# A change to a kernel

A Trainium2 kernel in Tile for eight cores. Each change is traced through the code before it is run; then its result is given, and at the end why.

## The inputs

From the reference program:

~~~python
kernel_name = 'mk_sandwich_d1_jaxref_r4_0c3b91'
_drawn_inputs = setup_float32
def setup_float32(seed: int=0):
    np.random.seed(seed)
    _w = jnp.asarray
    def _L0_attn_setup():
        import jax, jax.numpy as jnp
        import numpy as np
        D_MODEL = 256
        H = 16
        DH = D_MODEL // H
        WIN = 7
        PAD = WIN // 2
        B, L = (2, 1024)
        key = jax.random.key(0)
        ks = jax.random.split(key, 12)
        s = lambda k, shape: jax.random.normal(k, shape, dtype=jnp.float32) * 0.02
        return {'x': jax.random.normal(ks[0], (B, L, D_MODEL), dtype=jnp.float32), 'wq': s(ks[1], (D_MODEL, D_MODEL)), 'wk': s(ks[2], (D_MODEL, D_MODEL)), 'wv': s(ks[3], (D_MODEL, D_MODEL)), 'wo': s(ks[4], (D_MODEL, D_MODEL)), 'bo': s(ks[5], (D_MODEL,)), 'cw1': s(ks[6], (H, 32, 1)), 'cb1': s(ks[7], (H, 32)), 'cw2': s(ks[8], (H, 32, 32)), 'cb2': s(ks[9], (H, 32)), 'cw3': s(ks[10], (H, 1, 32)), 'cb3': s(ks[11], (H, 1))}
    _L0_attn_in = _L0_attn_setup()
    def _L0_ffn_setup():
        import jax, jax.numpy as jnp
        import numpy as np
        B, T, D, H, E = (4, 512, 256, 512, 8)
        TOP_K = int(E * 0.25)
        key = jax.random.key(0)
        ks = jax.random.split(key, 6)
        x = jax.random.normal(ks[0], (B, T, D), dtype=jnp.float32)
        gate = jax.random.normal(ks[1], (D, E), dtype=jnp.float32)
        W1 = jax.random.normal(ks[2], (E, D, H), dtype=jnp.float32) * D ** (-0.5)
        b1 = jnp.zeros((E, H), dtype=jnp.float32)
        W2 = jax.random.normal(ks[3], (E, H, D), dtype=jnp.float32) * H ** (-0.5)
        b2 = jnp.zeros((E, D), dtype=jnp.float32)
        return {'x': x, 'gate': gate, 'W1': W1, 'b1': b1, 'W2': W2, 'b2': b2}
    _L0_ffn_in = _L0_ffn_setup()
    _d = {'L0_attn_x': _L0_attn_in['x'], 'L0_attn_wq': _L0_attn_in['wq'], 'L0_attn_wk': _L0_attn_in['wk'], 'L0_attn_wv': _L0_attn_in['wv'], 'L0_attn_wo': _L0_attn_in['wo'], 'L0_attn_bo': _L0_attn_in['bo'], 'L0_attn_cw1': _L0_attn_in['cw1'], 'L0_attn_cb1': _L0_attn_in['cb1'], 'L0_attn_cw2': _L0_attn_in['cw2'], 'L0_attn_cb2': _L0_attn_in['cb2'], 'L0_attn_cw3': _L0_attn_in['cw3'], 'L0_attn_cb3': _L0_attn_in['cb3'], 'L0_ffn_gate': _L0_ffn_in['gate'], 'L0_ffn_W1': _L0_ffn_in['W1'], 'L0_ffn_b1': _L0_ffn_in['b1'], 'L0_ffn_W2': _L0_ffn_in['W2'], 'L0_ffn_b2': _L0_ffn_in['b2']}
    _x0 = _d['L0_attn_x']
    _d['L0_attn_x'] = jax.random.normal(jax.random.fold_in(jax.random.key(0), 1), (4, 1024, 256), dtype=_x0.dtype)
    del _x0
    return _d
def setup_float32(seed=0):
    import zlib
    import numpy as np
    out = dict(_drawn_inputs(seed))
    spreads = {'L0_ffn_b1': (0.0, 0.1), 'L0_ffn_b2': (0.0, 0.1)}
    factors = {'L0_attn_cw1': 26.175,
     'L0_attn_cb1': 64.0,
     'L0_attn_cw2': 21.86,
     'L0_attn_cb2': 53.43,
     'L0_attn_cw3': 23.31,
     'L0_attn_cb3': 8.0}
    for name, (base, spread) in spreads.items():
        noise = np.random.default_rng([zlib.crc32(name.encode()), seed]).standard_normal(out[name].shape)
        drawn = base * np.exp(spread * noise) if base else spread * noise
        out[name] = jnp.asarray(drawn.astype(out[name].dtype))
    for name, factor in factors.items():
        out[name] = (out[name] * factor).astype(out[name].dtype)
    return out
def setup_inputs():
    return {k: jnp.asarray(v).astype(jnp.bfloat16) for k, v in setup_float32(0).items()}
~~~

## The kernel

This version passes the check below.

~~~python
import numpy as np
import ml_dtypes
import concourse.bass as bass
import concourse.tile as tile
from concourse import mybir
from concourse.libnrt import PhysicalAddress, get_dma_mask_from_physical, logical_to_physical_core_id
F32 = mybir.dt.float32
BF16 = mybir.dt.bfloat16
F16 = mybir.dt.float16
ALU = mybir.AluOpType
ACT = mybir.ActivationFunctionType
AX = mybir.AxisListType
W = 7
TOK = 512
HT = 256
KW = HT + 6
D = 256
E = 8
HID = 512
DSC = 1024.0
def input_shard_spec():
    return {}
def _consts():
    r = np.arange(112)
    rw, rh = r // 16, r % 16
    sel = np.zeros((112, W, 2, 128), np.float32)
    for w in range(W):
        for c in range(2):
            for ch in range(128):
                sel[w * 16 + c * 8 + ch // 16, w, c, ch] = 1.0
    sel = sel.reshape(112, W * 2 * 128)
    same = DSC * (rh[:, None] == rh[None, :]).astype(np.float32)
    wmask = (rw[:, None] == np.arange(W)[None, :]).astype(np.float32)
    rep = (np.arange(16)[:, None] == rh[None, :]).astype(np.float32)
    bones = (np.arange(128)[:, None] // 16 == np.arange(8)[None, :]).astype(np.float32)
    ident = np.eye(128, dtype=np.float32)
    halo = np.ones((8, 12), np.float32)
    for r_ in range(8):
        halo[r_, 0:3] = r_ % 2
        halo[r_, 9:12] = 1 - r_ % 2
    pos = np.broadcast_to(np.linspace(0, 1, W, dtype=np.float32)[None], (128, W))
    parts = (("pos", pos), ("wmask", wmask), ("rep", rep), ("same", same), ("same_eps", same * 1e-9))
    cf = np.zeros((128, sum(a.shape[1] for _, a in parts)), np.float32)
    o = {}
    k = 0
    for nm, a in parts:
        cf[: a.shape[0], k : k + a.shape[1]] = a
        o[nm] = (k, a.shape[1])
        k += a.shape[1]
    return sel, np.concatenate([ident, bones], 1), cf, o, halo
def kernel(tc, ins, outs):
    nc = tc.nc
    out = outs[0]
    x, wq, wk, wv, wo, bo = (ins["L0_attn_" + n] for n in ("x", "wq", "wk", "wv", "wo", "bo"))
    cw1, cb1, cw2, cb2, cw3, cb3 = (ins["L0_attn_" + n] for n in ("cw1", "cb1", "cw2", "cb2", "cw3", "cb3"))
    gate, W1, b1, W2, b2 = (ins["L0_ffn_" + n] for n in ("gate", "W1", "b1", "W2", "b2"))
    xf = x.rearrange("b l d -> (b l) d")
    of = out.rearrange("b l d -> (b l) d")
    sel_np, idb_np, cf_np, cfo, halo_np = _consts()
    sel_d = nc.inline_tensor(sel_np.astype(np.float16), name="c_sel")
    idb_d = nc.inline_tensor(idb_np.astype(ml_dtypes.bfloat16), name="c_idb")
    cf_d = nc.inline_tensor(cf_np, name="c_cf")
    halo_d = nc.inline_tensor(halo_np, name="c_halo")
    pid = nc.sync.partition_id()
    from contextlib import ExitStack
    with ExitStack() as ctx:
        cst = ctx.enter_context(tc.tile_pool(name="cst", bufs=1))
        wrk = ctx.enter_context(tc.tile_pool(name="wrk", bufs=2))
        ps = ctx.enter_context(tc.tile_pool(name="ps", bufs=2, space=bass.MemoryType.PSUM))
        pacc = ctx.enter_context(tc.tile_pool(name="pacc", bufs=1, space=bass.MemoryType.PSUM))
        ms = ExitStack()
        ms.enter_context(tc.manual_schedule())
        nc.scalar.preload_act_table_set("natural_log_exp_and_others")
        idb = cst.tile([128, 136], BF16, name="idb")
        nc.scalar.dma_start(idb[:], idb_d[:, :])
        wn = [cst.tile([128, 2, D], BF16, name=f"wn{i}") for i in range(4)]
        for i, w_ in ((1, wk), (0, wq)):
            nc.scalar.dma_start(wn[i][:], w_.rearrange("(m p) i -> p m i", p=128))
        cft = cst.tile([128, cf_np.shape[1]], F32, name="cft")
        nc.scalar.dma_start(cft[:], cf_d[:, :])
        x_h = [cst.tile([128, 2, D], BF16, name=f"x_{h}") for h in range(2)]
        xh = cst.tile([12, D], BF16, name="xh")
        hstart = (pid // 2) * 1024 + 512 - (pid % 2) * 3
        nc.sync.dma_start(x_h[0][:], xf[bass.ds(pid * TOK, HT), :].rearrange("(t p) d -> p t d", p=128))
        nc.sync.dma_start(xh[3:9, :], xf[bass.ds(pid * TOK + HT - 3, 6), :])
        nc.sync.dma_start(xh[0:3, :], xf[bass.ds(hstart, 3), :])
        nc.sync.dma_start(xh[9:12, :], xf[bass.ds(hstart, 3), :])
        hm = cst.tile([12, 1], F32, name="hm")
        nc.sync.dma_start(hm[:], halo_d[bass.ds(pid, 1), :].rearrange("a b -> b a"))
        def cf(nm, p=128):
            k, n = cfo[nm]
            return cft[0:p, k : k + n]
        nc.sync.dma_start(x_h[1][:], xf[bass.ds(pid * TOK + HT, HT), :].rearrange("(t p) d -> p t d", p=128))
        nc.sync.dma_start(wn[2][:], wv.rearrange("(m p) i -> p m i", p=128))
        nc.sync.dma_start(wn[3][:], wo.rearrange("(m p) i -> p m i", p=128))
        sel = cst.tile([112, W * 2, 128], F16, name="sel")
        nc.sync.dma_start(sel[:], sel_d[:, :].rearrange("p (a b) -> p a b", b=128))
        gate_sb = cst.tile([128, 2, E], BF16, name="gate_sb")
        nc.sync.dma_start(gate_sb[:], gate.rearrange("(k p) e -> p k e", p=128))
        b1b = cst.tile([32, 128], BF16, name="b1b")
        nc.sync.dma_start(b1b[:], b1.rearrange("e (m p) -> (e m) p", p=128))
        b2_sb = cst.tile([8, D], BF16, name="b2_sb")
        nc.sync.dma_start(b2_sb[:], b2[:, :])
        w1s = [cst.tile([128, 2, HID], BF16, name=f"w1_{e}") for e in range(E)]
        w2s = [cst.tile([128, 4, D], BF16, name=f"w2_{e}") for e in range(E)]
        for e in range(E):
            nc.sync.dma_start(w1s[e][:], W1[e].rearrange("(k p) h -> p k h", p=128))
            nc.sync.dma_start(w2s[e][:], W2[e].rearrange("(k p) d -> p k d", p=128))
        bd = cst.tile([128, 4, 4, 32], BF16, name="bd")
        nc.gpsimd.memset(bd[:], 0.0)
        w3 = cst.tile([128, 64], BF16, name="w3")
        nc.gpsimd.memset(w3[:], 0.0)
        cw2b = cst.tile([128, 4, 32], BF16, name="cw2b")
        nc.gpsimd.dma_start(cw2b[:], cw2.rearrange("(g a) j i -> (a j) g i", g=4))
        cv = cst.tile([16, 128], BF16, name="cv")
        nc.gpsimd.dma_start(cv[0:4, :], cw1.rearrange("(g a) i o -> g (a i o)", g=4))
        nc.gpsimd.dma_start(cv[4:8, :], cb1.rearrange("(g a) i -> g (a i)", g=4))
        nc.gpsimd.dma_start(cv[8:12, :], cb2.rearrange("(g a) i -> g (a i)", g=4))
        nc.gpsimd.dma_start(cv[12:16, :], cw3.rearrange("(g a) o i -> g (a o i)", g=4))
        cb3b = cst.tile([16, 1], BF16, name="cb3b")
        with nc.allow_non_contiguous_dma("tiny conn bias"):
            nc.gpsimd.dma_start(cb3b[:], cb3[:, :])
        bo_sb = cst.tile([1, D], BF16, name="bo_sb")
        nc.gpsimd.dma_start(bo_sb[:], bo.rearrange("(a d) -> a d", a=1))
        c16 = cst.tile([128, 136], F16, name="c16")
        id16 = c16[:, 0:128]
        bones = c16[:, 128:136]
        idf = cst.tile([128, 128], F32, name="idf")
        identf = idf[:]
        dum = cst.tile([128, 512], F16, name="dum")
        nc.vector.memset(dum[:], 0.0)
        ones = cst.tile([1, 128], F16, name="ones")
        nc.vector.memset(ones[:], 1.0)
        onec = cst.tile([128, 1], BF16, name="onec")
        nc.vector.memset(onec[:], 1.0)
        epst = cst.tile([128, 1], F32, name="epst")
        nc.vector.memset(epst[:], 1e-5)
        nc.vector.tensor_copy(c16[:], idb[:])
        def warm(n, cols, tag="y"):
            pool = pacc if tag in ("y", "s") else ps
            d_ = pool.tile([128, 512], F32, name="dmy", tag=tag)
            for _ in range(n):
                nc.tensor.matmul(d_[:, 0:cols], dum[:, 0:128], dum[:, 0:cols], start=True, stop=True)
        def rstd_of(var, n, nm):
            l = wrk.tile([128, n], F32, name="ln_" + nm, tag=f"ln_t{n}", bufs=3)
            nc.scalar.activation(l[:], var, ACT.Ln, bias=epst[:])
            r = wrk.tile([128, n], F32, name="rs_" + nm, tag=f"rs_t{n}", bufs=4)
            nc.scalar.activation(r[:], l[:], ACT.Exp, scale=-0.5)
            return r
        st = cst.tile([128, 5, 6], F32, name="st")
        mvA = cst.tile([128, 3, 2], F32, name="mvA")
        mvB = cst.tile([128, 2, 2], F32, name="mvB")
        nc.vector.memset(mvA[:, 2, :], 1.0)
        xnT = [cst.tile([128, 2, KW], F16, name=f"xnT{h}") for h in range(2)]
        xn = [cst.tile([128, 2, D], F16, name=f"xn{h}") for h in range(2)]
        xnh = cst.tile([12, D], F16, name="xnh")
        mn = cst.tile([128, 4], F32, name="mn")
        nb = cst.tile([128, 2], F32, name="nb")
        def ln1A():
            for t in range(2):
                nc.vector.bn_stats(st[:, t], x_h[0][:, t])
            nc.vector.bn_aggr(mvA[:, 0], st[:, 0])
            nc.vector.bn_stats(st[0:12, 4], xh[:])
            nc.vector.bn_aggr(mvA[:, 1], st[:, 1])
            nc.vector.bn_aggr(mvA[0:12, 2], st[0:12, 4])
            rs = rstd_of(mvA[:, :, 1], 3, "l10")
            nc.gpsimd.tensor_scalar(mn[:, 0:2], mvA[:, 0:2, 0], -1.0, None, ALU.mult)
            yield
            for t in range(2):
                nc.vector.tensor_scalar(xn[0][:, t], x_h[0][:, t], mvA[:, t, 0:1], rs[:, t : t + 1], ALU.subtract, ALU.mult)
            nc.vector.tensor_tensor(rs[0:12, 2:3], rs[0:12, 2:3], hm[:], ALU.mult)
            nc.vector.tensor_scalar(xnh[:], xh[:], mvA[0:12, 2, 0:1], rs[0:12, 2:3], ALU.subtract, ALU.mult)
            yield
            px = [ps.tile([128, HT], F16, name="px", tag=("f1", "f2")[k]) for k in range(2)]
            pxh = ps.tile([128, 2, 16], F16, name="pxh", tag="e")
            for t in range(2):
                for k in range(2):
                    nc.tensor.transpose(px[k][:, t * 128 : (t + 1) * 128], xn[0][:, t, k * 128 : (k + 1) * 128], id16)
            for k in range(2):
                nc.tensor.transpose(pxh[:, k, 0:12], xnh[:, k * 128 : (k + 1) * 128], id16[0:12, 0:12])
            nc.vector.tensor_copy(xnT[0][:, 0, 3 : 3 + HT], px[0][:])
            nc.scalar.copy(xnT[0][:, 1, 3 : 3 + HT], px[1][:])
            nc.vector.tensor_copy(xnT[0][:, :, 0:3], pxh[:, :, 0:3])
            nc.vector.tensor_copy(xnT[0][:, :, 3 + HT :], pxh[:, :, 6:9])
            nc.vector.tensor_copy(xnT[1][:, :, 0:3], pxh[:, :, 3:6])
            nc.vector.tensor_copy(xnT[1][:, :, 3 + HT :], pxh[:, :, 9:12])
            yield
        def ln1B():
            for t in range(2):
                nc.vector.bn_stats(st[:, 2 + t], x_h[1][:, t])
            for t in range(2):
                nc.vector.bn_aggr(mvB[:, t], st[:, 2 + t])
            nc.gpsimd.tensor_scalar(mn[:, 2:4], mvB[:, :, 0], -1.0, None, ALU.mult)
            yield
            rs = rstd_of(mvB[:, :, 1], 2, "l11")
            nc.gpsimd.tensor_tensor(nb[:], mn[:, 2:4], rs[:], ALU.mult)
            yield
            for t in range(2):
                nc.scalar.activation(xn[1][:, t], x_h[1][:, t], ACT.Identity, scale=rs[:, t : t + 1], bias=nb[:, t : t + 1])
                yield
            px = ps.tile([128, 2, HT], F16, name="px", tag="f1")
            for t in range(2):
                for k in range(2):
                    nc.tensor.transpose(px[:, k, t * 128 : (t + 1) * 128], xn[1][:, t, k * 128 : (k + 1) * 128], id16)
            nc.scalar.copy(xnT[1][:, :, 3 : 3 + HT], px[:])
            yield
        wT = cst.tile([128, 3, 2, D], BF16, name="wT")
        woT = cst.tile([128, 2, D], F16, name="woT")
        def wtrans(i):
            pt = ps.tile([128, 2, D], BF16, name="pt", tag="f2")
            for m in range(2):
                for k in range(2):
                    nc.tensor.transpose(pt[:, k, m * 128 : (m + 1) * 128], wn[i][:, m, k * 128 : (k + 1) * 128], idb[:, 0:128])
            return pt
        qT = [cst.tile([128, 2, HT], F16, name=f"qT{h}") for h in range(2)]
        kT = [cst.tile([128, 2, KW], F16, name=f"kT{h}") for h in range(2)]
        kT1 = [cst.tile([128, 2, KW], F16, name=f"kT1{h}") for h in range(2)]
        vT = [cst.tile([128, 2, KW], F16, name=f"vT{h}") for h in range(2)]
        vT1 = [cst.tile([128, 2, KW], F16, name=f"vT1{h}") for h in range(2)]
        def qkv(h):
            def kv(i, dst, dst1):
                for m in range(2):
                    pk = ps.tile([128, KW], F32, name="pk", tag="f1" if h or m == 0 else "f2")
                    for k in range(2):
                        nc.tensor.matmul(pk[:], wT[:, i, k, m * 128 : (m + 1) * 128], xnT[h][:, k], start=(k == 0), stop=(k == 1))
                    if m or h or i == 2:
                        nc.scalar.copy(dst[:, m], pk[:])
                    else:
                        nc.vector.tensor_copy(dst[:, m], pk[:])
                nc.gpsimd.tensor_copy(dst1[:, :, 0 : KW - 1], dst[:, :, 1:KW])
            kv(1, kT[h], kT1[h])
            yield
            pq = ps.tile([128, 2, HT], F32, name="pq", tag="f1" if h else "e")
            for m in range(2):
                for k in range(2):
                    nc.tensor.matmul(pq[:, m], wT[:, 0, k, m * 128 : (m + 1) * 128], xnT[h][:, k, 3 : 3 + HT], start=(k == 0), stop=(k == 1))
            nc.scalar.copy(qT[h][:], pq[:])
            yield
            kv(2, vT[h], vT1[h])
            yield
        cn = {}
        lnc = cst.tile([112, 1], F32, name="lnc")
        Dm = cst.tile([112, 112], F16, name="Dm")
        def conn():
            pcv = ps.tile([128, 16], BF16, name="pcv", tag="f1")
            nc.tensor.transpose(pcv[:], cv[:], idb[0:16, 0:16])
            cvT = cst.tile([128, 4, 4], F32, name="cvT")
            nc.vector.tensor_copy(cvT[:], pcv[:].rearrange("p (a b) -> p a b", a=4))
            for a in range(4):
                nc.gpsimd.tensor_copy(bd[32 * a : 32 * a + 32, :, a, :], cw2b[32 * a : 32 * a + 32])
            h1 = cst.tile([128, 4, W], F32, name="h1")
            nc.gpsimd.tensor_tensor(h1[:], cvT[:, 0].unsqueeze(2).to_broadcast([128, 4, W]), cf("pos").unsqueeze(1).to_broadcast([128, 4, W]), ALU.mult)
            nc.gpsimd.tensor_tensor(h1[:], h1[:], cvT[:, 1].unsqueeze(2).to_broadcast([128, 4, W]), ALU.add)
            for a in range(4):
                nc.gpsimd.tensor_copy(w3[32 * a : 32 * a + 32, a::20], cvT[32 * a : 32 * a + 32, 3])
            cb3f = cst.tile([16, 1], F32, name="cb3f")
            nc.gpsimd.tensor_copy(cb3f[:], cb3b[:])
            yield
            pbd = ps.tile([128, 4, 128], BF16, name="pbd", tag="e")
            for g in range(4):
                nc.tensor.transpose(pbd[:, g], bd[:, g].rearrange("p a b -> p (a b)"), idb[:, 0:128])
            h1b = cst.tile([128, 4, W], F16, name="h1b")
            nc.scalar.activation(h1b[:], h1[:], ACT.Gelu)
            yield
            bdT = cst.tile([128, 4, 128], BF16, name="bdT")
            nc.scalar.copy(bdT[:], pbd[:])
            yield
            ph = ps.tile([128, 4, W], F32, name="ph", tag="f1")
            for g in range(4):
                nc.tensor.matmul(ph[:, g], bdT[:, g], h1b[:, g], start=True, stop=True)
            h2 = cst.tile([128, 4, W], F32, name="h2")
            nc.vector.tensor_tensor(h2[:], ph[:], cvT[:, 2].unsqueeze(2).to_broadcast([128, 4, W]), ALU.add)
            h2b = cst.tile([128, 4, W], F16, name="h2b")
            nc.scalar.activation(h2b[:], h2[:], ACT.Gelu)
            nc.scalar.preload_act_table_set("natural_log_exp_and_others")
            yield
            pc = ps.tile([16, W], F32, name="pc", tag="f1")
            for g in range(4):
                nc.tensor.matmul(pc[:], w3[:, g * 16 : g * 16 + 16], h2b[:, g], start=(g == 0), stop=(g == 3))
            cc = cst.tile([16, W], F32, name="cc")
            nc.vector.tensor_scalar(cc[:], pc[:], cb3f[:], None, ALU.add)
            cm = cst.tile([16, 1], F32, name="cm")
            nc.vector.tensor_reduce(cm[:], cc[:], AX.X, ALU.max, negate=True)
            ce = cst.tile([16, W], F32, name="ce")
            cs = cst.tile([16, 1], F32, name="cs")
            nc.scalar.activation(ce[:], cc[:], ACT.Exp, bias=cm[:], accum_out=cs[:])
            cl = cst.tile([16, 1], F32, name="cl")
            nc.scalar.activation(cl[:], cs[:], ACT.Ln)
            yield
            lc = cst.tile([16, W], F32, name="lc")
            nc.vector.tensor_scalar(lc[:], cc[:], cm[:], cl[:], ALU.add, ALU.subtract)
            yield
            pcr = ps.tile([112, W], F32, name="pcr", tag="f1")
            nc.tensor.matmul(pcr[:], cf("rep", 16), lc[:], start=True, stop=True)
            cm7 = cst.tile([112, W], F32, name="cm7")
            nc.vector.tensor_tensor(cm7[:], pcr[:], cf("wmask", 112), ALU.mult)
            yield
            nc.vector.reduce_sum(lnc[:], cm7[:], axis=AX.X)
            cve = cst.tile([112, 1], F32, name="cve")
            nc.scalar.activation(cve[:], lnc[:], ACT.Exp)
            yield
            nc.vector.scalar_tensor_tensor(Dm[:], cf("same", 112), cve[:], cf("same_eps", 112), ALU.mult, ALU.add)
            yield
        b1T = cst.tile([128, 32], F32, name="b1T")
        boc = cst.tile([1, 2, D], F16, name="boc")
        def wo_prep():
            pws = ps.tile([128, 2], F32, name="pws", tag="f1")
            for k in range(2):
                for m in range(2):
                    nc.tensor.matmul(pws[:, k : k + 1], wn[3][:, m, k * 128 : (k + 1) * 128], onec[:], start=(m == 0), stop=(m == 1))
            pt = wtrans(3)
            bs = cst.tile([1, 1], F32, name="bs")
            nc.vector.reduce_sum(bs[:], bo_sb[:], axis=AX.X)
            ws = cst.tile([128, 2], F32, name="ws")
            nc.vector.tensor_scalar(ws[:], pws[:], -1.0 / D, None, ALU.mult)
            nc.vector.tensor_scalar(bs[:], bs[:], -1.0 / D, None, ALU.mult)
            for k in range(2):
                nc.vector.tensor_scalar(woT[:, k], pt[:, k], ws[:, k : k + 1], None, ALU.add)
            nc.vector.tensor_scalar(boc[:], bo_sb[:].unsqueeze(1).to_broadcast([1, 2, D]), bs[:], None, ALU.add)
            yield
            pb1 = ps.tile([128, 32], BF16, name="pb1", tag="f1")
            nc.tensor.transpose(pb1[:], b1b[:], idb[0:32, 0:32])
            nc.vector.tensor_copy(b1T[:], pb1[:])
            yield
        def shifted(a, a1, h, w):
            return a[h][:, :, w : w + HT] if w % 2 == 0 else a1[h][:, :, w - 1 : w - 1 + HT]
        x1 = [cst.tile([128, 2, D], F32, name=f"x1{h}") for h in range(2)]
        xn2T = [cst.tile([128, 2, HT], F16, name=f"xn2T{h}") for h in range(2)]
        G = [cst.tile([128, 2, E], F32, name=f"G{h}") for h in range(2)]
        gT = [cst.tile([8, HT], F16, name=f"gT{h}") for h in range(2)]
        def attn_scores(h, lag):
            pss = pacc.tile([128, 2, W, 16], F32, name="pss", tag="s")
            pend = []
            def mm(w, pr):
                for m in range(2):
                    for t in range(2):
                        nc.tensor.matmul(pss[:, t, w, m * 8 : m * 8 + 8], pr[:, m, t * 128 : (t + 1) * 128], bones, start=True, stop=True)
            for w in [0, 2, 4, 6, 1, 3, 5]:
                pr = wrk.tile([128, 2, HT], F16, name="pr", bufs=5)
                nc.vector.tensor_tensor(pr[:], qT[h][:], shifted(kT, kT1, h, w), ALU.mult)
                pend.append((w, pr))
                if len(pend) > lag:
                    mm(*pend.pop(0))
                yield
            while pend:
                mm(*pend.pop(0))
            yield
            mx = wrk.tile([128, 2, 16], F32, name="mx")
            nc.vector.tensor_reduce(mx[:], pss[:].rearrange("p t w h -> p t h w"), AX.X, ALU.max)
            sd = wrk.tile([128, 2, W, 16], F32, name="sd")
            for t in range(2):
                nc.vector.tensor_tensor(sd[:, t], pss[:, t], mx[:, t].unsqueeze(1).to_broadcast([128, W, 16]), ALU.subtract)
            cn["sd", h] = sd
            yield
        def softmax(h):
            sd = cn["sd", h]
            psT = ps.tile([112, HT], F32, name="psT", tag="e")
            for t in range(2):
                nc.tensor.transpose(psT[:, t * 128 : (t + 1) * 128], sd[:, t].rearrange("p w h -> p (w h)"), identf)
            eT = wrk.tile([112, HT], F16, name="eT")
            nc.scalar.activation(eT[:], psT[:], ACT.Exp, scale=0.25)
            yield
            pden = ps.tile([112, HT], F32, name="pden", tag="e")
            nc.tensor.matmul(pden[:], Dm[:], eT[:], start=True, stop=True)
            lnd = wrk.tile([112, HT], F32, name="lnd")
            nc.scalar.activation(lnd[:], pden[:], ACT.Ln, scale=1.0 / DSC)
            yield
            df = wrk.tile([112, HT], F32, name="df")
            nc.vector.scalar_tensor_tensor(df[:], psT[:], 0.25, lnd[:], ALU.mult, ALU.subtract)
            fT = wrk.tile([112, HT], F16, name="fT")
            nc.scalar.activation(fT[:], df[:], ACT.Exp, bias=lnc[:])
            cn["fT", h] = fT
            yield
        def attn_av(h, lag):
            fT = cn["fT", h]
            pav = pacc.tile([128, 2, HT], F32, name="pav", tag="y")
            pend = []
            order = [0, 2, 4, 6, 1, 3, 5]
            def mm(w, u):
                nc.tensor.matmul(pav[:], id16, u[:], start=(w == 0), stop=(w == 5))
            for i, w in enumerate(order):
                pe = ps.tile([128, 2, HT], F32, name="pe", tag="e" if h or i % 4 < 2 else "f2")
                for m in range(2):
                    nc.tensor.matmul(pe[:, m], sel[:, w * 2 + m], fT[:], start=True, stop=True)
                u = wrk.tile([128, 2, HT], F16, name="u", bufs=6)
                if i % 3 == 0 or (h == 0 and i % 2 == 0):
                    nc.vector.tensor_tensor(u[:], pe[:], shifted(vT, vT1, h, w), ALU.mult)
                else:
                    eb = wrk.tile([128, 2, HT], F16, name="eb", bufs=3)
                    nc.scalar.copy(eb[:], pe[:])
                    nc.vector.tensor_tensor(u[:], eb[:], shifted(vT, vT1, h, w), ALU.mult)
                pend.append((w, u))
                if len(pend) > lag:
                    mm(*pend.pop(0))
                yield
            while pend:
                mm(*pend.pop(0))
                if h:
                    yield
            py = [ps.tile([128, D], F32, name="py", tag="e") for t in range(2)]
            for t in range(2):
                nc.tensor.matmul(py[t][:], ones[:], boc[:, t], start=True, stop=False)
            av = wrk.tile([128, 2, HT], F16, name="av")
            nc.vector.tensor_copy(av[:, 0], pav[:, 0])
            nc.scalar.copy(av[:, 1], pav[:, 1])
            yield
            for t in range(2):
                for m in range(2):
                    nc.tensor.matmul(py[t][:], av[:, m, t * 128 : (t + 1) * 128], woT[:, m], start=False, stop=(m == 1))
            cn["py", h] = py
            yield
        def post(h):
            py = cn["py", h]
            r1, r2, v2 = [], [], []
            for t in range(2):
                v1 = wrk.tile([128, 2], F32, name="v1", bufs=4)
                s1 = wrk.tile([128, 6], F32, name="s1", bufs=4)
                nc.vector.bn_stats(s1[:], py[t][:])
                nc.vector.bn_aggr(v1[:], s1[:])
                r1.append(rstd_of(v1[:, 1:2], 1, "y1"))
            yield
            for t in range(2):
                nc.vector.scalar_tensor_tensor(x1[h][:, t], py[t][:], r1[t][:], x_h[h][:, t], ALU.mult, ALU.add)
                sq2 = wrk.tile([128, D], BF16, name="sq2", tag="sq", bufs=3)
                v2 = wrk.tile([128, 1], F32, name="v2", bufs=4)
                nc.scalar.activation(sq2[:], x1[h][:, t], ACT.Square, bias=mn[:, 2 * h + t : 2 * h + t + 1], accum_out=v2[:])
                l2 = wrk.tile([128, 1], F32, name="l2", bufs=4)
                nc.scalar.activation(l2[:], v2[:], ACT.Ln, scale=1.0 / D, bias=epst[:])
                r2.append(wrk.tile([128, 1], F32, name="r2", bufs=4))
                nc.scalar.activation(r2[t][:], l2[:], ACT.Exp, scale=-0.5)
            yield
            xn2 = wrk.tile([128, 2, D], F16, name="xn2")
            for t in range(2):
                nc.vector.tensor_scalar(xn2[:, t], x1[h][:, t], mn[:, 2 * h + t : 2 * h + t + 1], r2[t][:], ALU.add, ALU.mult)
            yield
            px2 = [ps.tile([128, HT], F16, name="px2", tag="e") for k in range(2)]
            for t in range(2):
                for k in range(2):
                    nc.tensor.transpose(px2[k][:, t * 128 : (t + 1) * 128], xn2[:, t, k * 128 : (k + 1) * 128], id16)
            nc.vector.tensor_copy(xn2T[h][:, 0], px2[0][:])
            nc.scalar.copy(xn2T[h][:, 1], px2[1][:])
            yield
        acc = [[cst.tile([128, D], F32, name=f"acc{h}{t}") for t in range(2)] for h in range(2)]
        def gating(h):
            plg = ps.tile([128, 2, E], F32, name="plg", tag="e")
            for t in range(2):
                for k in range(2):
                    nc.tensor.matmul(plg[:, t], xn2T[h][:, k, t * 128 : (t + 1) * 128], gate_sb[:, k], start=(k == 0), stop=(k == 1))
            yield
            sh = [128, 2, E]
            lg = wrk.tile(sh, F32, name="lg")
            nc.vector.tensor_copy(lg[:], plg[:])
            top = wrk.tile(sh, F32, name="top")
            for t in range(2):
                nc.vector.max(top[:, t], lg[:, t])
            lm = wrk.tile(sh, F32, name="lm")
            nc.vector.tensor_tensor(lm[:], lg[:], top[:, :, 0:1].to_broadcast(sh), ALU.subtract)
            le = wrk.tile(sh, F32, name="le")
            nc.scalar.activation(le[:], lm[:], ACT.Exp)
            msk = wrk.tile(sh, F32, name="msk")
            nc.vector.tensor_tensor(msk[:], lg[:], top[:, :, 1:2].to_broadcast(sh), ALU.is_ge)
            yield
            S = wrk.tile([128, 2], F32, name="S")
            nc.vector.reduce_sum(S[:], le[:], axis=AX.X)
            gm = wrk.tile(sh, F32, name="gm")
            nc.vector.tensor_tensor(gm[:], le[:], msk[:], ALU.mult)
            S2 = wrk.tile([128, 2], F32, name="S2")
            nc.vector.reduce_sum(S2[:], gm[:], axis=AX.X)
            nc.vector.scalar_tensor_tensor(S2[:], S[:], 1e-12, S2[:], ALU.mult, ALU.max)
            nc.vector.reciprocal(S2[:], S2[:])
            nc.vector.tensor_tensor(G[h][:], gm[:], S2[:].unsqueeze(2).to_broadcast(sh), ALU.mult)
            Gb = wrk.tile(sh, F16, name="Gb")
            nc.vector.tensor_copy(Gb[:], G[h][:])
            yield
            pgt = ps.tile([8, HT], F16, name="pgt", tag="e")
            for t in range(2):
                nc.tensor.transpose(pgt[:, t * 128 : (t + 1) * 128], Gb[:, t], id16)
            nc.vector.tensor_copy(gT[h][:], pgt[:])
            yield
            pb = ps.tile([128, 2, D], F32, name="pb", tag="e")
            for t in range(2):
                nc.tensor.matmul(pb[:, t], gT[h][:, t * 128 : (t + 1) * 128], b2_sb[:], start=True, stop=True)
            for t in range(2):
                nc.scalar.copy(acc[h][t][:], pb[:, t])
            yield
        hTs = {}
        def w1_unit(h, e, mm2):
            if mm2 == 0:
                hTs[h, e] = wrk.tile([128, 4, HT], BF16, name="hT", bufs=9)
            hT = hTs[h, e]
            p1 = ps.tile([128, 2, HT], F32, name="p1", tag="f1")
            for m_ in range(2):
                m = mm2 * 2 + m_
                for k in range(2):
                    nc.tensor.matmul(p1[:, m_], w1s[e][:, k, m * 128 : (m + 1) * 128], xn2T[h][:, k], start=(k == 0), stop=(k == 1))
            for m_ in range(2):
                m = mm2 * 2 + m_
                b = b1T[:, e * 4 + m : e * 4 + m + 1]
                if (m == 3 and e % 2 == 0) if h == 0 else m % 2:
                    nc.vector.tensor_scalar(hT[:, m], p1[:, m_], b, 0.0, ALU.add, ALU.max)
                else:
                    nc.scalar.activation(hT[:, m], p1[:, m_], ACT.Relu, bias=b)
        def w2_unit(h, e, t):
            p2 = ps.tile([128, D], F32, name="p2", tag="f2")
            for k in range(4):
                nc.tensor.matmul(p2[:], hTs[h, e][:, k, t * 128 : (t + 1) * 128], w2s[e][:, k], start=(k == 0), stop=(k == 3))
            nc.vector.scalar_tensor_tensor(acc[h][t][:], p2[:], G[h][:, t, e : e + 1], acc[h][t][:], ALU.mult, ALU.add)
        def ffn(h):
            T0 = tail(1, 0)
            if h == 0:
                for e in range(E + 3):
                    for i in range(2):
                        if e < E:
                            w1_unit(h, e, i)
                            yield
                        if e > 2:
                            w2_unit(h, e - 3, i)
                            yield
            else:
                for e in range(E):
                    for i in range(2):
                        w1_unit(h, e, i)
                        yield
                for t in range(2):
                    for e in range(E):
                        w2_unit(h, e, t)
                        if t == 1 and e in (1, 3):
                            next(T0)
                        yield
        fin = {}
        def tail(h, t):
            s_ = wrk.tile([128, 6], F32, name="s3", bufs=4)
            v_ = wrk.tile([128, 2], F32, name="v3", bufs=4)
            nc.vector.bn_stats(s_[:], acc[h][t][:])
            nc.vector.bn_aggr(v_[:], s_[:])
            r_ = rstd_of(v_[:, 1:2], 1, "y2")
            yield
            a2 = wrk.tile([128, D], F32, name="a2", bufs=2)
            nc.vector.tensor_scalar(a2[:], acc[h][t][:], v_[:, 0:1], r_[:], ALU.subtract, ALU.mult)
            nc.vector.tensor_tensor(fin[h, t], a2[:], x1[h][:, t], ALU.add)
            yield
        def run(main, filler=(), ratio=1.0):
            fl = iter(filler)
            c = 0.0
            for _ in main:
                c += ratio
                while c >= 1.0:
                    c -= 1.0
                    next(fl, None)
            for _ in fl:
                pass
        def chain(*gs):
            for g in gs:
                yield from g
        def wev(i, eng):
            pt = wtrans(i)
            if eng:
                nc.scalar.copy(wT[:, i], pt[:])
            else:
                nc.vector.tensor_copy(wT[:, i], pt[:])
        finA = cst.tile([128, 2, D], BF16, name="finA")
        finB = [cst.tile([128, D], BF16, name=f"finB{t}") for t in range(2)]
        for t in range(2):
            fin[0, t] = finA[:, t]
            fin[1, t] = finB[t][:]
        def go(g, n=1):
            for _ in range(n):
                next(g, None)
        warm(4, 512)
        wev(1, True)
        wev(0, True)
        warm(5, 512)
        L = ln1A()
        go(L)
        nc.scalar.preload_act_table_set("gelu_and_others")
        nc.gpsimd.tensor_copy(idf[:], idb[:, 0:128])
        C = conn()
        go(C)
        warm(2, 512)
        go(L, 2)
        go(C)
        L1 = ln1B()
        go(L1)
        warm(2, 512)
        Q = qkv(0)
        go(Q, 2)
        go(C)
        wev(2, True)
        S = attn_scores(0, 1)
        WO = wo_prep()
        go(S, 2)
        go(C)
        go(Q)
        go(S, 2)
        warm(1, 512)
        go(C)
        go(S, 2)
        warm(1, 512)
        go(C)
        go(S)
        go(L1)
        go(C)
        go(S, 2)
        go(C)
        go(L1)
        go(C)
        SM = softmax(0)
        go(SM)
        go(L1)
        warm(2, 512)
        go(WO)
        go(SM)
        go(L1)
        warm(1, 512)
        go(SM)
        warm(2, 512)
        AV = attn_av(0, 2)
        Q1 = qkv(1)
        go(AV, 3)
        go(WO)
        go(Q1)
        go(AV, 2)
        go(Q1)
        go(AV, 20)
        P = post(0)
        S1 = attn_scores(1, 2)
        go(P)
        warm(4, 512, "f2")
        go(P)
        go(S1)
        warm(2, 512, "f2")
        go(P)
        go(S1)
        go(P)
        ms.close()
        for g in (gating(0), Q1, S1, softmax(1), attn_av(1, 1), post(1), gating(1), ffn(0), tail(0, 0), tail(0, 1), ffn(1), tail(1, 1)):
            for _ in g:
                pass
        ev = [cst.tile([128, 8, 2, D], BF16, name="evA")] + [cst.tile([128, 8, D], BF16, name=f"evB{t}") for t in range(2)]
        srcs = [finA, finB[0], finB[1]]
        def dram(t, r0, r1):
            return of[r0 * TOK : r1 * TOK, :].rearrange("(r t p) d -> p r t d", p=128, t=4)[:, :, t]
        with tc.collective(replica_groups=[list(range(8))], shared_outs=[a[:] for a in ev], sems=3) as cc_:
            for arm in tc.SwitchCoreId([mybir.EngineType.Pool, mybir.EngineType.SP], n=256):
                rank = arm.logical % 8
                if rank == 0:
                    cc_.wait_entry_barrier(synchronizes=[a[:] for a in ev])
                    tot = 0
                    for r in range(1, 8):
                        src = logical_to_physical_core_id(arm.logical - rank + r, arm.node_id_4)
                        tot += bin(get_dma_mask_from_physical(src, arm.pa.phys)).count("1")
                    for i in range(3):
                        if i == 0:
                            for t in range(2):
                                nc.sync.dma_start(dram(t, 0, 1), finA[:, t].unsqueeze(1))
                        else:
                            nc.sync.dma_start(dram(1 + i, 0, 1), finB[i - 1][:].unsqueeze(1))
                        cc_.wait_inc(cc_.sems[i], tot, acquire=[ev[i][:]])
                        if i == 0:
                            for t in range(2):
                                nc.sync.dma_start(dram(t, 1, 8), ev[0][:, 1:8, t])
                        else:
                            nc.sync.dma_start(dram(1 + i, 1, 8), ev[i][:, 1:8])
                else:
                    dst = logical_to_physical_core_id(arm.logical - rank, arm.node_id_4)
                    pa = PhysicalAddress.from_phys(dst, node_id=arm.node_id_4)
                    for i in range(3):
                        cc_.remote_dma(
                            ev[i][:, rank],
                            srcs[i][:],
                            remote_sem=cc_.sems[i],
                            pid=pa.pnc,
                            routing_id=pa.rid,
                            dma_engine_mask=get_dma_mask_from_physical(arm.pa.phys, dst),
                        )
~~~

## The check

Each version is built for the chip and then run in the instruction-level simulator with its race detector on. The run must end, and the outputs must be finite and agree with the reference within bounds. A version can fail by a data race, a semaphore race, a deadlock, NaN or inf, wrong values, a read of memory that it has not written, or a refusal by the build. The simulator fills memory that was never written with NaN and refuses most reads of bytes that still belong to an earlier tile. Tile gives a tile its slot at its first write; tiles of one tag take their slots in the order in which the code first writes them, while other ready work may be reordered; a deadlock over slots is found when the kernel is built.

## Change 1, to the kernel above

~~~diff
--- before.py
+++ after.py
@@ -182,6 +182,7 @@
             nc.scalar.copy(xnT[0][:, 1, 3 : 3 + HT], px[1][:])
             nc.vector.tensor_copy(xnT[0][:, :, 0:3], pxh[:, :, 0:3])
             nc.vector.tensor_copy(xnT[0][:, :, 3 + HT :], pxh[:, :, 6:9])
+            yield
             nc.vector.tensor_copy(xnT[1][:, :, 0:3], pxh[:, :, 3:6])
             nc.vector.tensor_copy(xnT[1][:, :, 3 + HT :], pxh[:, :, 9:12])
             yield
@@ -206,8 +207,8 @@
             yield
         wT = cst.tile([128, 3, 2, D], BF16, name="wT")
         woT = cst.tile([128, 2, D], F16, name="woT")
-        def wtrans(i):
-            pt = ps.tile([128, 2, D], BF16, name="pt", tag="f2")
+        def wtrans(i, tag="f2"):
+            pt = ps.tile([128, 2, D], BF16, name="pt", tag=tag)
             for m in range(2):
                 for k in range(2):
                     nc.tensor.transpose(pt[:, k, m * 128 : (m + 1) * 128], wn[i][:, m, k * 128 : (k + 1) * 128], idb[:, 0:128])
@@ -217,27 +218,19 @@
         kT1 = [cst.tile([128, 2, KW], F16, name=f"kT1{h}") for h in range(2)]
         vT = [cst.tile([128, 2, KW], F16, name=f"vT{h}") for h in range(2)]
         vT1 = [cst.tile([128, 2, KW], F16, name=f"vT1{h}") for h in range(2)]
-        def qkv(h):
-            def kv(i, dst, dst1):
-                for m in range(2):
-                    pk = ps.tile([128, KW], F32, name="pk", tag="f1" if h or m == 0 else "f2")
-                    for k in range(2):
-                        nc.tensor.matmul(pk[:], wT[:, i, k, m * 128 : (m + 1) * 128], xnT[h][:, k], start=(k == 0), stop=(k == 1))
-                    if m or h or i == 2:
-                        nc.scalar.copy(dst[:, m], pk[:])
-                    else:
-                        nc.vector.tensor_copy(dst[:, m], pk[:])
-                nc.gpsimd.tensor_copy(dst1[:, :, 0 : KW - 1], dst[:, :, 1:KW])
-            kv(1, kT[h], kT1[h])
-            yield
-            pq = ps.tile([128, 2, HT], F32, name="pq", tag="f1" if h else "e")
-            for m in range(2):
-                for k in range(2):
-                    nc.tensor.matmul(pq[:, m], wT[:, 0, k, m * 128 : (m + 1) * 128], xnT[h][:, k, 3 : 3 + HT], start=(k == 0), stop=(k == 1))
-            nc.scalar.copy(qT[h][:], pq[:])
-            yield
-            kv(2, vT[h], vT1[h])
-            yield
+        def proj(h, i, m, tag, eng):
+            n = HT if i == 0 else KW
+            pk = ps.tile([128, KW], F32, name="pk", tag=tag)
+            for k in range(2):
+                nc.tensor.matmul(pk[:, 0:n], wT[:, i, k, m * 128 : (m + 1) * 128], xnT[h][:, k, 3 : 3 + HT] if i == 0 else xnT[h][:, k], start=(k == 0), stop=(k == 1))
+            d_ = (qT, kT, vT)[i][h][:, m]
+            if eng:
+                nc.scalar.copy(d_, pk[:, 0:n])
+            else:
+                nc.vector.tensor_copy(d_, pk[:, 0:n])
+        def shift(i, h):
+            a, b_ = ((kT, kT1), (vT, vT1))[i - 1]
+            nc.gpsimd.tensor_copy(b_[h][:, :, 0 : KW - 1], a[h][:, :, 1:KW])
         cn = {}
         lnc = cst.tile([112, 1], F32, name="lnc")
         Dm = cst.tile([112, 112], F16, name="Dm")
@@ -265,7 +258,7 @@
             bdT = cst.tile([128, 4, 128], BF16, name="bdT")
             nc.scalar.copy(bdT[:], pbd[:])
             yield
-            ph = ps.tile([128, 4, W], F32, name="ph", tag="f1")
+            ph = ps.tile([128, 4, W], F32, name="ph", tag="e")
             for g in range(4):
                 nc.tensor.matmul(ph[:, g], bdT[:, g], h1b[:, g], start=True, stop=True)
             h2 = cst.tile([128, 4, W], F32, name="h2")
@@ -274,7 +267,7 @@
             nc.scalar.activation(h2b[:], h2[:], ACT.Gelu)
             nc.scalar.preload_act_table_set("natural_log_exp_and_others")
             yield
-            pc = ps.tile([16, W], F32, name="pc", tag="f1")
+            pc = ps.tile([16, W], F32, name="pc", tag="e")
             for g in range(4):
                 nc.tensor.matmul(pc[:], w3[:, g * 16 : g * 16 + 16], h2b[:, g], start=(g == 0), stop=(g == 3))
             cc = cst.tile([16, W], F32, name="cc")
@@ -289,7 +282,6 @@
             yield
             lc = cst.tile([16, W], F32, name="lc")
             nc.vector.tensor_scalar(lc[:], cc[:], cm[:], cl[:], ALU.add, ALU.subtract)
-            yield
             pcr = ps.tile([112, W], F32, name="pcr", tag="f1")
             nc.tensor.matmul(pcr[:], cf("rep", 16), lc[:], start=True, stop=True)
             cm7 = cst.tile([112, W], F32, name="cm7")
@@ -308,17 +300,20 @@
             for k in range(2):
                 for m in range(2):
                     nc.tensor.matmul(pws[:, k : k + 1], wn[3][:, m, k * 128 : (k + 1) * 128], onec[:], start=(m == 0), stop=(m == 1))
-            pt = wtrans(3)
+            pt = wtrans(3, "f1")
+            yield
             bs = cst.tile([1, 1], F32, name="bs")
             nc.vector.reduce_sum(bs[:], bo_sb[:], axis=AX.X)
             ws = cst.tile([128, 2], F32, name="ws")
             nc.vector.tensor_scalar(ws[:], pws[:], -1.0 / D, None, ALU.mult)
+            yield
             nc.vector.tensor_scalar(bs[:], bs[:], -1.0 / D, None, ALU.mult)
+            nc.vector.tensor_scalar(boc[:], bo_sb[:].unsqueeze(1).to_broadcast([1, 2, D]), bs[:], None, ALU.add)
+            yield
             for k in range(2):
-                nc.vector.tensor_scalar(woT[:, k], pt[:, k], ws[:, k : k + 1], None, ALU.add)
-            nc.vector.tensor_scalar(boc[:], bo_sb[:].unsqueeze(1).to_broadcast([1, 2, D]), bs[:], None, ALU.add)
-            yield
-            pb1 = ps.tile([128, 32], BF16, name="pb1", tag="f1")
+                nc.scalar.activation(woT[:, k], pt[:, k], ACT.Identity, bias=ws[:, k : k + 1])
+                yield
+            pb1 = ps.tile([128, 32], BF16, name="pb1", tag="f2")
             nc.tensor.transpose(pb1[:], b1b[:], idb[0:32, 0:32])
             nc.vector.tensor_copy(b1T[:], pb1[:])
             yield
@@ -347,6 +342,8 @@
             yield
             mx = wrk.tile([128, 2, 16], F32, name="mx")
             nc.vector.tensor_reduce(mx[:], pss[:].rearrange("p t w h -> p t h w"), AX.X, ALU.max)
+            if h == 0:
+                yield
             sd = wrk.tile([128, 2, W, 16], F32, name="sd")
             for t in range(2):
                 nc.vector.tensor_tensor(sd[:, t], pss[:, t], mx[:, t].unsqueeze(1).to_broadcast([128, W, 16]), ALU.subtract)
@@ -534,10 +531,10 @@
             nc.vector.bn_stats(s_[:], acc[h][t][:])
             nc.vector.bn_aggr(v_[:], s_[:])
             r_ = rstd_of(v_[:, 1:2], 1, "y2")
-            yield
             a2 = wrk.tile([128, D], F32, name="a2", bufs=2)
-            nc.vector.tensor_scalar(a2[:], acc[h][t][:], v_[:, 0:1], r_[:], ALU.subtract, ALU.mult)
-            nc.vector.tensor_tensor(fin[h, t], a2[:], x1[h][:, t], ALU.add)
+            nc.vector.tensor_scalar(a2[:], acc[h][t][:], v_[:, 0:1], None, ALU.subtract)
+            yield
+            nc.vector.scalar_tensor_tensor(fin[h, t], a2[:], r_[:], x1[h][:, t], ALU.mult, ALU.add)
             yield
         def run(main, filler=(), ratio=1.0):
             fl = iter(filler)
@@ -552,8 +549,8 @@
         def chain(*gs):
             for g in gs:
                 yield from g
-        def wev(i, eng):
-            pt = wtrans(i)
+        def wev(i, eng, tag="f2"):
+            pt = wtrans(i, tag)
             if eng:
                 nc.scalar.copy(wT[:, i], pt[:])
             else:
@@ -574,66 +571,88 @@
         go(L)
         nc.scalar.preload_act_table_set("gelu_and_others")
         nc.gpsimd.tensor_copy(idf[:], idb[:, 0:128])
+        go(L)
         C = conn()
         go(C)
-        warm(2, 512)
-        go(L, 2)
+        warm(1, 512)
+        go(L)
         go(C)
         L1 = ln1B()
         go(L1)
-        warm(2, 512)
-        Q = qkv(0)
-        go(Q, 2)
-        go(C)
-        wev(2, True)
+        warm(1, 512)
+        proj(0, 0, 0, "f1", 1)
+        proj(0, 1, 0, "f2", 0)
+        proj(0, 0, 1, "f1", 1)
+        proj(0, 1, 1, "f2", 0)
+        go(C)
+        shift(1, 0)
+        wev(2, True, "e")
         S = attn_scores(0, 1)
         WO = wo_prep()
-        go(S, 2)
-        go(C)
-        go(Q)
-        go(S, 2)
+        go(S, 3)
+        go(C)
+        warm(2, 512)
+        go(S, 1)
+        go(C)
+        go(L)
+        proj(0, 2, 0, "f1", 1)
+        proj(0, 2, 1, "f2", 1)
+        shift(2, 0)
+        go(S)
+        go(WO)
         warm(1, 512)
-        go(C)
-        go(S, 2)
+        go(S)
         warm(1, 512)
-        go(C)
         go(S)
+        warm(1, 512)
+        go(S)
+        go(S)
+        go(C)
         go(L1)
-        go(C)
-        go(S, 2)
-        go(C)
-        go(L1)
+        go(S)
+        warm(2, 512)
         go(C)
         SM = softmax(0)
         go(SM)
+        go(C)
+        go(L1)
+        go(WO)
+        warm(2, 512)
+        go(SM)
+        go(L1)
+        warm(3, 512)
+        go(SM)
+        go(WO)
         go(L1)
         warm(2, 512)
-        go(WO)
-        go(SM)
-        go(L1)
-        warm(1, 512)
-        go(SM)
-        warm(2, 512)
         AV = attn_av(0, 2)
-        Q1 = qkv(1)
         go(AV, 3)
         go(WO)
-        go(Q1)
         go(AV, 2)
-        go(Q1)
+        go(WO)
         go(AV, 20)
         P = post(0)
+        go(P)
+        proj(1, 1, 0, "f1", 1)
+        warm(2, 512, "f2")
+        proj(1, 1, 1, "f1", 1)
+        go(P)
+        shift(1, 1)
+        proj(1, 0, 0, "f1", 0)
+        warm(2, 512, "f2")
+        proj(1, 0, 1, "f1", 0)
+        go(P)
         S1 = attn_scores(1, 2)
-        go(P)
-        warm(4, 512, "f2")
-        go(P)
-        go(S1)
-        warm(2, 512, "f2")
-        go(P)
         go(S1)
         go(P)
         ms.close()
-        for g in (gating(0), Q1, S1, softmax(1), attn_av(1, 1), post(1), gating(1), ffn(0), tail(0, 0), tail(0, 1), ffn(1), tail(1, 1)):
+        def qv():
+            go(WO)
+            proj(1, 2, 0, "f1", 1)
+            proj(1, 2, 1, "f1", 1)
+            shift(2, 1)
+            yield
+        for g in (qv(), gating(0), S1, softmax(1), attn_av(1, 1), post(1), gating(1), ffn(0), tail(0, 0), tail(0, 1), ffn(1), tail(1, 1)):
             for _ in g:
                 pass
         ev = [cst.tile([128, 8, 2, D], BF16, name="evA")] + [cst.tile([128, 8, D], BF16, name=f"evB{t}") for t in range(2)]
~~~

### Trace

1. The diff, hunk by hunk.
 - `ln1A`: one `yield` splits off the two `xnT[1]` halo copies. `pxh` (tag e) lives longer.
 - `wtrans` and `wev` gain a `tag`.
 - `qkv` becomes `proj` and `shift`; `pk` takes any tag.
 - `conn`: `ph` and `pc` move from f1 to e. The `yield` between `lc` and `pcr` goes; `pcr` stays f1.
 - `wo_prep`: `pt` moves to f1, five yields replace one before `pb1`, `woT` is written by ScalarE, and `pb1` moves to f2.
 - `attn_scores`: a yield after `mx` for h=0.
 - `tail`: the subtraction comes before the yield, a fused multiply-add after it.
 - The driver list is rewritten; `qv()` is added after `ms.close()`.

2. PSUM space. `ps` has `bufs=2` and tags f1, f2, e, so six banks; `pacc` has s and y, so two. That is 8 banks, the number the Trainium skill gives. `pk` is 262 × 4 = 1048 bytes, within 2 KiB. No tag is added, so space closes.

3. Counting the generators.
 - `ln1A` yields four times: stats, `xnh`, first copies, halo copies. `go(L)` comes after creation, after `idf`, before the second `go(C)`, and before `proj(0, 2, ...)`: four.
 - `conn` now yields eight times: (1) `cb3f`, (2) `h1b`, (3) `bdT`, (4) `h2b`, (5) `cl`, (6) `lc`, `pcr`, `cm7`, (7) `cve`, (8) `Dm`. Eight `go(C)` calls exist.
 - `attn_scores(0)` yields ten times, and 3+1+1+1+1+1+1+1 = 10. `cn["sd", h]` exists before `SM`.
 - `ln1B` yields five times, with five `go(L1)`.
 - `wo_prep` yields six times: (1) `pws` and `pt`, (2) `ws`, (3) `boc`, (4) and (5) `woT`, (6) `b1T`. Five calls lie in the driver and the sixth in `qv()`.

4. Are values written before use? `proj(0, 1, m)` reads all of `xnT[0]`, whose halos are copied before the new yield. `kT1[0]` is filled by `shift(1, 0)` before w=1 on the fifth `go(S)`. `Dm` is written on C8, before the second `go(SM)` reads it. `woT` is finished on WO5, before `go(AV, 20)` reaches `py`. `xnT[1]` is complete after L4 and L1-5, before `proj(1, ...)`. `b1T` comes in `qv()`, before `ffn(0)`. No unwritten read.

5. Tag e around `wev(2, True, "e")`. Live tiles are `pxh` (halo reads still to come at L4) and `pbd`, whose last reader is `nc.scalar.copy(bdT[:], pbd[:])` on C3, before the call. Does the new `pt` have to wait for `pxh`? Slots come from a free pool, so the slot of `pbd` serves. `ph` then takes the slot that `nc.scalar.copy(wT[:, i], pt[:])` frees, and `pc` the slot that `h2` frees. At L4 `pxh` ends. This closes given a free pool; strict rotation would not allow it.

6. Tag f1, in order.
 - `pcv` and the `px` for k=0 are consumed by `cvT` and the `xnT[0]` copy.
 - `proj(0, 0, 0)` and `proj(0, 0, 1)` are drained by ScalarE, then `proj(0, 2, 0, "f1", 1)` likewise.
 - WO1 writes `pws` and then `pt = wtrans(3, "f1")`. Both f1 slots are now occupied.
 - The reader of `pws` is `nc.vector.tensor_scalar(ws[:], pws[:], -1.0 / D, ...)`, in WO2. The readers of `pt` are the `woT` activations of WO4 and WO5.

7. Which f1 tile comes next? After WO1 the driver runs `go(S)` five times with warms on tag y, then `go(C)`. By step 3 that is C6: `pcr = ps.tile([112, W], F32, name="pcr", tag="f1")` and its matmul. WO2 appears only after `go(L1)`, `go(S)`, C7, `go(SM)`, C8 and `go(L1)`. So at the first write of `pcr` both slots belong to tiles with unexecuted readers.

8. Can the readers run anyway? This stretch is inside `tc.manual_schedule()`, which closes only at `ms.close()`. In the order of the code, VectorE meets `nc.vector.tensor_tensor(cm7[:], pcr[:], ...)` on C6 before `ws` on WO2. The Trainium skill gives VectorE's queue as strict FIFO. The circle is: `pcr` matmul waits for a slot; the earliest slot is freed by `ws`; `ws` stands behind `cm7` on VectorE; `cm7` waits for the `pcr` matmul. The other slot needs WO5, later still. With the tags and slots as written, only hoisting `ws` above `cm7` would open it. How strictly `manual_schedule` keeps the written order is not in the printed lines; its name and the hand-interleaved list point to kept order.

9. Why did the old code avoid this? There `pt` used f2, and `pws` and `pt` were both read before the first yield of `wo_prep`; no f1 tile was held across a `go`.

10. Other later f1 tiles: `px` on L1-5 would find the `pws` slot free after WO2 while `pt` still holds the other. The `proj(1, ...)` calls come after WO5. These close once C6 is passed.

11. Operands. `woT` by `ACT.Identity` reads a bf16 PSUM tile, legal for ScalarE reads at element alignment, with an fp32 `[128, 1]` SBUF bias and an SBUF output. It computes `pt + ws`, as before. In `tail`, `scalar_tensor_tensor` gives `a2 * r_ + x1` from two SBUF inputs starting at partition 0, so quadrants agree; the arithmetic equals the old form. `T0` reads `acc[1][0]` after all eight `w2_unit` calls for t=0. `a2` has two slots and at most two tails live. `proj` accumulates k=0 then k=1 in one group per bank, so no `first_mm` cuts another group.

12. Weighing. Values, counts, operands and space close. The one fault is the f1 slot circle: `pws` and `pt` held from WO1 to WO2 and WO5 while C6 asks for a third f1 tile. Under kept order it is certain and met when the kernel is built, before any value is computed. The remaining doubt is whether the scheduler may lift `ws` ahead. The forecast is a slot deadlock at `pcr`.

Verdict before the run: it deadlocks (chance of passing: 15 in 100).

### Result

The version deadlocked.

~~~text
concourse.bass_interp.DeadlockException: Deadlock detected!
Tile pcr_453 (needed by I-454, InstMatmult from kernel.py::286) is waiting for a slot of tag 'f1' of pool 'ps' (bufs=2); all of that tag's slots are held by pt_422, pws_417.
If the tiles on a line above must be live at the same time, raise bufs= for their tag or give some of them another tag.
Core 0, ins I-456, InstTensorTensor from kernel.py::288 deadlocked waiting for instruction I-454, InstMatmult from kernel.py::286 to complete in instruction I-456
Core 0, ins I-463, InstTensorTensor from kernel.py::349 deadlocked waiting for instruction I-456, InstTensorTensor from kernel.py::288 to start in instruction I-463
Core 0, ins I-464, InstTensorTensor from kernel.py::349 deadlocked waiting for instruction I-463, InstTensorTensor from kernel.py::349 to start in instruction I-464
Core 0, ins I-466, InstMatmult from kernel.py::143 deadlocked waiting for instruction I-454, InstMatmult from kernel.py::286 to start in instruction I-466
Core 0, ins I-467, InstMatmult from kernel.py::143 deadlocked waiting for instruction I-466, InstMatmult from kernel.py::143 to start in instruction I-467
Core 0, ins I-468, InstTensorReduce from kernel.py::290 deadlocked waiting for instruction I-456, InstTensorTensor from kernel.py::288 to complete in instruction I-468
Core 0, ins I-468, InstTensorReduce from kernel.py::290 deadlocked waiting for instruction I-464, InstTensorTensor from kernel.py::349 to start in instruction I-468
Core 0, ins I-470, InstActivation from kernel.py::292 deadlocked waiting for instruction I-468, InstTensorReduce from kernel.py::290 to complete in instruction I-470
Core 0, ins I-472, InstMatmult from kernel.py::356 deadlocked waiting for instruction I-463, InstTensorTensor from kernel.py::349 to complete in instruction I-472
Core 0, ins I-472, InstMatmult from kernel.py::356 deadlocked waiting for instruction
~~~

## Trying a fix

Steps 7 and 8 found this fault: `pcr_453`, needed by I-454, is refused an f1 slot held by `pws_417` and `pt_422`, and I-456 is the `cm7` product. `pcr` needs a slot outside f1; tag e has `pc` read by `cc` and `pxh` finished at L4.

~~~diff
--- before.py
+++ after.py
@@ -283,5 +283,5 @@
             lc = cst.tile([16, W], F32, name="lc")
             nc.vector.tensor_scalar(lc[:], cc[:], cm[:], cl[:], ALU.add, ALU.subtract)
-            pcr = ps.tile([112, W], F32, name="pcr", tag="f1")
+            pcr = ps.tile([112, W], F32, name="pcr", tag="e")
             nc.tensor.matmul(pcr[:], cf("rep", 16), lc[:], start=True, stop=True)
             cm7 = cst.tile([112, W], F32, name="cm7")
~~~

On C6 tag e holds no tile with a later-written reader, so `pcr` gets a slot and `cm7` frees it before `psT` and `pden` need theirs. No bank is added. In f1 the next tile is `px` on L1-5, after WO2 has released `pws`; the `proj(1, ...)` tiles follow WO5. The remaining risk is a second fault, in values or ordering, that the deadlock hid. The recounted yields and tags show none. Chance of passing: 89 in 100.

The patched version passed the check.

The run confirms that `pcr` fits under tag e and that the later f1 tiles find slots; the patched version was not run on a chip. The patch cures the fault for the check. It gives up only the f1 tag of `pcr`; all else of the change stays. The sentence "`pcr` needs a slot outside f1" before the patch is too strong: by the slot count, a `go(WO)` written before C6 would free the slot of `pws`. No run tested that.

## Why change 1 failed

The deciding rule is that, once both slots of a tag are held, the readers that free one of them must be able to run without waiting for the next tile of that tag. Inside `tc.manual_schedule()` a reader that stands on its engine behind an instruction waiting for that next tile cannot run. Here `ws`, which frees the slot of `pws`, stands behind `cm7` on VectorE, and the readers of `pt` need `ws`. It comes from the finite slots of a tag together with the kept order on VectorE, whose FIFO queue the Trainium skill gives. A last reader written after the next tile is not a fault by itself if nothing before it on its engine, and none of its inputs, waits for that tile.

Before the change, `pt` used f2, and `pws` and `pt` were both read before the first yield of `wo_prep`.

On a chip. The build stops while the instructions are being ordered, so no program exists and nothing reaches a chip.

The trace in hindsight. The forecast was right, by the true cause. Steps 6 to 8 decided it.

One count in step 7 is false: between the first `go(WO)` and the sixth `go(C)` the driver runs `go(S)` four times, not five. The slip does not touch the argument, since no `attn_scores` step writes an f1 tile.

Step 8 left open how strictly `manual_schedule` keeps the written order; the result settles it here, since `ws` was not lifted above `cm7`. Step 5 rested on a free slot pool. The deadlock message names only `pcr_453` as waiting for a slot, and the patched version, which keeps `wev(2, True, "e")`, ran through. Step 10's claim that later f1 tiles close is likewise borne out by that pass. No second fault showed.

To carry over. When a hand-scheduled change moves a tile to another PSUM tag or puts a yield between its write and its last read, list that tag's tiles in the driver's order. Where all slots are held at the next tile's first write, check that the last readers of one held tile can run without waiting for that next tile, directly or through the order of their engine. Writing those readers before the next tile is the simple way to ensure it.
